# A change to a kernel

A Trainium2 kernel in raw Bass. Each change is traced through the code before it is run; then its result is given, and at the end why.

## The inputs

The reference program's inputs, by name, type and shape:

~~~text
x: float32 [8, 128, 256]
ctx_2048: float32 [8, 128, 256]
g_xattn: float32 [2]
g_ffn: float32 [2]
L0_xattn_ln_w: float32 [256]
L0_xattn_ln_b: float32 [256]
L0_xattn_wq: float32 [2048, 256]
L0_xattn_wq_scale: float32 []
L0_xattn_q_in_scale: float32 [256]
L0_xattn_wqx: float32 [2048, 256]
L0_xattn_wqx_scale: float32 []
L0_xattn_qx_in_scale: float32 [256]
L0_xattn_wk: float32 [1024, 256]
L0_xattn_wk_scale: float32 []
L0_xattn_k_in_scale: float32 [256]
L0_xattn_wv: float32 [1024, 256]
L0_xattn_wv_scale: float32 []
L0_xattn_v_in_scale: float32 [256]
L0_xattn_w_kv_x: float32 [2048, 256]
L0_xattn_qln_w: float32 [128]
L0_xattn_qln_b: float32 [128]
L0_xattn_kln_w: float32 [128]
L0_xattn_kln_b: float32 [128]
L0_xattn_qxln_w: float32 [128]
L0_xattn_qxln_b: float32 [128]
L0_xattn_kxln_w: float32 [128]
L0_xattn_kxln_b: float32 [128]
L0_xattn_wproj: float32 [256, 4096]
L0_xattn_proj_w_scale: float32 []
L0_xattn_proj_in_scale: float32 []
L0_xattn_proj_smooth: float32 [4096]
L0_ffn_Wg: float32 [8, 256]
L0_ffn_W1: float32 [8, 176, 256]
L0_ffn_W2: float32 [8, 176, 256]
L0_ffn_W3: float32 [8, 256, 176]
L1_xattn_WQ: float32 [128, 128]
L1_xattn_WK: float32 [128, 128]
L1_xattn_WV: float32 [128, 128]
L1_ffn_gate_weight: float32 [8, 256]
L1_ffn_wi: float32 [8, 256, 1024]
L1_ffn_wo: float32 [8, 1024, 256]
~~~

## The kernel

This version passes the check below. Parts that the changes do not touch are left out, as marked.

~~~python
import concourse.bass as bass
from concourse import mybir
from contextlib import ExitStack
F32 = mybir.dt.float32
F32R = mybir.dt.float32r
BF16 = mybir.dt.bfloat16
U16 = mybir.dt.uint16
U32 = mybir.dt.uint32
ALU = mybir.AluOpType
ACT = mybir.ActivationFunctionType
AX = mybir.AxisListType
P = 128
NB, DM = 8, 256
KD = DM // P
# ... lines 15 to 24 left out
TB = 512
NBLK, TPB = NB * P // TB, TB // P
E1, I1, CAP = 8, 1024, 160
NI = I1 // P
# ... lines 29 to 31 left out
def flamingo(nc, x_in, ctxT_in, params_in, wqkv_in, wkvx_in, wproj_in, ident_in, w12_in, w3_in, wg_in, sel_in,
             table_in, ctx_in, wqkv1_in, gw_in, wiwo_in, out):
    es = ExitStack()
    with es:
# ... lines 36 to 38 left out
        def wait(eng, s, value):
            if isinstance(value, int) and value <= 0:
                return
            eng.wait_ge(s, value)
        top = [(nc.sbuf_base + 63) // 64 * 64]
        def place(name, shape, dt, at=None):
            size = 1
            for n in shape[1:]:
                size *= n
            size = (size * (2 if dt in (BF16, U16) else 4) + 31) // 32 * 32
            if at is None:
                at = top[0]
                top[0] += size
            return nc.alloc_sbuf_tensor_at(name, list(shape), dt, offset=at)
        X = place("X", [P, NB, DM], F32)
        ctx_at = top[0]
        CTXT = place("CTXT", [P, NB, KD, P], F32)
        ident = place("ident", [P, P], F32)
        prm = place("prm", [P, NPARAM], F32)
        col, at = {}, 0
# ... lines 59 to 70 left out
        region1_end = slot_wp = top[0]
# ... lines 72 to 103 left out
        PS = es.enter_context(nc.psum_tensor("PS", [P, 8, 512], F32))
        as4 = lambda bank: PS[:, bank].rearrange("p (j s) -> p j s", j=4)
        pP, pTq, pTk, pS, pPT, pO, pF = PS[:, 0:2], PS[:, 2], PS[:, 3], as4(4), as4(5), as4(6), PS[:, 7]
        at = region1
        def over(name, shape, dt=F32):
            nonlocal at
            size = 1
            for n in shape[1:]:
                size *= n
            t = place(name, shape, dt, at=at)
            at += (size * (2 if dt in (BF16, U16) else 4) + 31) // 32 * 32
            return t
# ... lines 116 to 121 left out
        slot_rest = at
        SLOT = 4 * (KD * I1 + NI * DM)
# ... lines 124 to 129 left out
        at = region2
        N = over("N", [P, NB, DM])
        NT = over("NT", [P, KD, NB * P])
# ... lines 133 to 137 left out
        st8 = over("st8", [P, NB, 6])
        sm8 = over("sm8", [P, 10, NB])
        WG = over("WG", [P, KD, E0])
        GW = over("GW", [P, KD, E1])
# ... lines 142 to 150 left out
        tri = over("tri", [P, P], BF16)
        ones = over("ones", [P, P], BF16)
        oh16 = over("oh16", [P, NB, 8], BF16)
        idx = over("idx", [P, NB], U32)
        rel = over("rel", [P, E1, NB])
        WQ1 = over("WQ1", [P, 3, P])
        work_at = at
        NTH = over("NTH", [P, KD, NB * P], F32R)
        NTL = over("NTL", [P, KD, NB * P], F32R)
        WTE = over("WTE", [16, NB * P], F32R)
        SEL = over("SEL", [16, HID], F32R)
        selraw_at = at
        sA = over("sA", [P, 2, TB])
        tB = over("tB", [P, 2, TB])
        hh = over("hh", [P, 2, TB])
        assert at <= nc.sbuf_usable_end, at
        selraw = place("selraw", [16, HID], F32, at=selraw_at)
        CTX = place("CTX", [P, NB, DM], F32, at=ctx_at)
        at = work_at
        CS = over("CS", [P, 2, DM])
        CV = over("CV", [P, 2, DM])
        QK = over("QK", [P, 2, 2, DM])
        VT = over("VT", [P, 2, 2, P])
        pr = over("pr", [P, 2, 3, P])
        prT = over("prT", [P, 2, 3, P])
# ... lines 176 to 188 stand in the diff
        eout = nc.dram_tensor("eout", [E1 * CAP, DM], F32, kind="Internal").ap()
        prm_in = sem("prm_in")
        x_in_s = [sem(f"x_in{i}") for i in range(2)]
        ctx_in_s = [sem(f"ctx_in{i}") for i in range(2)]
# ... lines 193 to 199 left out
        (ln_stats, n1_done, n2_done, lnT_done,
         qi_y, qi_clip, qi_and, qi_m, qi_t, xq_done, res_done) = [
            sem(n) for n in ("ln_stats", "n1_done", "n2_done", "lnT_done", "qi_y", "qi_clip", "qi_and", "qi_m",
# ... lines 203 to 209 left out
        MARKS = ("sums", "diff", "d2", "scaled", "var", "eps", "rstd")
        h_marks, ln_marks = [[sem(f"{kind}_{m}") for m in MARKS] for kind in ("heads", "ln")]
        hstd, ln_rstd = h_marks[-1], ln_marks[-1]
        MEAN, RSTD = 4, 8
        norm5_done, nbias_done, negative_done = sem("norm5_done"), sem("nbias_done"), sem("negative_done")
        LATER = 2 * NB
# ... lines 216 to 220 left out
        Z = {n: sem(n) for n in names}
# ... lines 222 to 224 left out
        ln_done, routing = sem("ln8_done"), sem("routing")
        first_T_done, out_done = sem("first_T_done"), sem("out_done")
        LAG_NORM, LAG_T, LAG_S, LAG_EXP, LAG_PT, LAG_O, LAG_ROUND, LAG_F = 1, 2, 3, 4, 5, 6, 7, 8
        def schedule(eng, step):
            for g in range(G):
                step(0, g, 0)
            with eng.Fori(1, NB - 1) as b:
                for g in range(G):
                    step(b, g, 1)
            for g in range(G):
                step(NB - 1, g, 2)
            for g in range(LAG_F):
                step(NB, g, 3)
        def unit(b, g, lag, kind):
            if kind == 0 and g < lag or kind == 3 and g >= lag:
# ... lines 240 to 254 stand in the diff
            sp.dma_start(prm[:, :], params_in).then_inc(prm_in, 16)
            sp.dma_start(ident[:, :], ident_in).then_inc(Z["ident_in_s"], 16)
            sp.dma_start(X[:, 0, :], x_in[0]).then_inc(x_in_s[0], 16)
            sp.dma_start(CTXT[:, 0], ctxT_in[:, 0]).then_inc(ctx_in_s[0], 16)
            n = 0
            for g in range(G):
# ... lines 261 to 267 left out
                if g == 0:
                    sp.dma_start(X[:, 1:NB, :], x_in[1:NB].rearrange("b p d -> p b d")).then_inc(x_in_s[1], 16)
                    sp.dma_start(CTXT[:, 1:NB], ctxT_in[:, 1:NB]).then_inc(ctx_in_s[1], 16)
            def expert_weights(e):
                sp.dma_start(WI[e][:, :, :], wiwo_in[e, :, 0:KD * I1].rearrange("p (k i) -> p k i", k=KD))\
                    .then_inc(wiwo_in_s[e], 16)
                sp.dma_start(WO[e][:, :, :], wiwo_in[e, :, KD * I1:].rearrange("p (c o) -> p c o", c=NI))\
                    .then_inc(wiwo_in_s[e], 16)
            sp.wait_ge(P_done, NB * G)
            for k in range(KD):
                sp.dma_start(W12[:, k], w12_in[:, k]).then_inc(Z["w12_in_s"], 16)
            sp.dma_start(W3[:, :, :], w3_in).then_inc(Z["w3_in_s"], 16)
            expert_weights(0)
            expert_weights(1)
            sp.wait_ge(res_done, NB + 1)
            sp.dma_start(WG[:, :, :], wg_in).then_inc(Z["wg_in_s"], 16)
            sp.dma_start(selraw[:, :], sel_in).then_inc(Z["sel_in_s"], 16)
            sp.dma_start(table[:, :], table_in).then_inc(Z["table_in_s"], 16)
            sp.dma_start(GW[:, :, :], gw_in).then_inc(Z["gw_in_s"], 16)
            sp.dma_start(WQ1[:, :, :], wqkv1_in).then_inc(Z["wqkv1_in_s"], 16)
            sp.dma_start(CTX[:, :, :], ctx_in.rearrange("b p d -> p b d")).then_inc(Z["ctx1_in_s"], 16)
            expert_weights(2)
            sp.wait_ge(Z["w12h"], KD)
            sp.wait_ge(Z["w12l"], KD)
            expert_weights(3)
            sp.wait_ge(Z["y_done"], NBLK * NJ + 2)
            for e in range(4, 7):
                expert_weights(e)
            sp.wait_ge(Z["E_done"], 1)
            expert_weights(7)
            for e in range(E1):
                sp.wait_ge(Z["eo_ev"], e + 1)
                sp.dma_start(eout[CAP * e:CAP * e + CAP].rearrange("(h r) o -> r h o", h=2), EO[:, e % 2])\
                    .then_inc(eo_out[e % 2], 16)
            for i in range(NB):
                sp.wait_ge(Z["fin_done"], i + 1)
                sp.dma_start(out[i], X[:, i, :]).then_inc(out_done, 16)
            sp.wait_ge(out_done, 16 * NB)
        @block.gpsimd
        def _(pool):
# ... lines 308 to 311 left out
            def mean_rstd(u, rows, stats, n, kind, ready, marks, negative=None):
                hsums, hdiff, hd2, hscaled, hvar, heps, hrstd = marks
                const = lambda i, m: consts[:, i:i + m, 0:n]
                tt = nc.gpsimd.tensor_tensor
                pool.wait_ge(ready, u + 1)
                tt(rows(3, 1), stats(1, 1), stats(4, 1), ALU.subtract).then_inc(hdiff, 1)
                tt(rows(0, 2), stats(1, 2), stats(4, 2), ALU.add).then_inc(hsums, 1)
                pool.wait_ge(hdiff, u + 1)
                tt(rows(2, 1), rows(3, 1), rows(3, 1), ALU.mult).then_inc(hd2, 1)
                pool.wait_ge(hsums, u + 1)
                pool.wait_ge(hd2, u + 1)
                tt(rows(4, 3), rows(0, 3), const(2 + 3 * kind, 3), ALU.mult).then_inc(hscaled, 1)
                if negative is not None:
                    tt(negative, rows(0, 1)[:, 0, n - 1:n], consts[:, 0, 0:1], ALU.mult).then_inc(negative_done, 1)
                pool.wait_ge(hscaled, u + 1)
                tt(rows(7, 1), rows(5, 1), rows(6, 1), ALU.add).then_inc(hvar, 1)
                pool.wait_ge(hvar, u + 1)
                tt(rows(9, 1), rows(7, 1), const(1, 1), ALU.add).then_inc(heps, 1)
                pool.wait_ge(heps, u + 1)
                tt(rows(8, 1), rows(9, 1), const(0, 1), ALU.pow).then_inc(hrstd, 1)
# ... lines 332 to 340 left out
            def batch_rstd(c, j):
                mean_rstd(2 * c + j, lambda i, m: lsm[:, j, i:i + m].unsqueeze(2),
                          lambda i, m: lst[:, j, i:i + m].unsqueeze(2), 1, 1, ln_stats, ln_marks)
            batch_rstd(0, 0)
            batch_rstd(0, 1)
            def step(b, g, kind):
                if kind == 0 and g < 4:
                    nc.gpsimd.dma_start(WP[:, 2 * g:2 * g + 2], wproj_in[:, 2 * g:2 * g + 2]).then_inc(wp_in[g], 16)
                at = unit(b, g, LAG_NORM, kind)
                if at:
                    heads(at[0], at[1] % 2)
# ... lines 352 to 372 stand in the diff
            for i in range(NB):
                nc.gpsimd.indirect_dma_start(out=GR[:, i, :], out_offset=None, in_=eout,
                                             in_offset=bass.IndirectOffsetOnAxis(ap=idx[:, i:i + 1], axis=0),
                                             bounds_check=E1 * CAP - 1, oob_is_err=False).then_inc(gathered, 16)
        @block.scalar
        def _(act):
# ... lines 379 to 382 left out
            def split_high(n):
                g, k = divmod(n, KD)
                act.wait_ge(stage_in[n % 3], 16 * (n // 3 + 1))
                for t, (a, b) in enumerate(((0, 256), (256, 384), (384, 512), (512, 768))):
                    last = nc.scalar.activation(WH[:, g, k, a:b], stage[:, n % 3, a:b], ACT.Identity,
                                                scale=wsc[:, t * KD + k:t * KD + k + 1])
                last.then_inc(wh_done, 1)
            def evacuate_projection(u, g):
# ... lines 391 to 395 left out
                nc.scalar.activation(V[:, g], pP[:, :, 384:512], ACT.Identity).then_inc(evP_done, 1)
# ... lines 397 to 403 left out
            def evacuate_queries(u, g):
                wait(act, S_done, u - 1)
                act.wait_ge(T_done, u + 1)
                for j in range(2):
                    last = nc.scalar.activation(QT[:, g % 2, 2 * j:2 * j + 2].rearrange("p j s -> p (j s)"),
                                                pTq[:, 256 * j:256 * j + 256], ACT.Identity,
                                                scale=qaff[:, 2 * j:2 * j + 1], bias=qaff[:, 2 * j + 1:2 * j + 2])
                last.then_inc(evTq_done, 1)
            def evacuate_keys(u, g):
                wait(act, S_done, u - 1)
                for j, name in enumerate(("k", "kx")):
                    last = nc.scalar.activation(KT[:, g % 2, j], pTk[:, P * j:P * j + P], ACT.Identity,
                                                scale=param(name + "_w"), bias=param(name + "_b"))
                last.then_inc(evTk_done, 1)
            def normalise_last(u, g):
                wait(act, T_done, u - 1)
                act.wait_ge(nbias_done, u + 1)
                nc.scalar.activation(nrm[:, g % 2, 5], raw[:, g % 2, 1, 2 * DH:3 * DH], ACT.Identity,
                                     scale=sm[:, g % 2, RSTD, 5:6], bias=nbias[:, g % 2, 1:2]).then_inc(norm5_done, 1)
            def prep_lnT(c):
                wait(act, qi_y, c)
                for k in range(KD):
                    last = nc.scalar.activation(lnT[:, k], pTk[:, 256 + P * k:256 + P * k + P], ACT.Identity,
                                                scale=param("ln_w", k), bias=param("ln_b", k))
                last.then_inc(lnT_done, 1)
            def out_scale(u, g):
                wait(act, cat_done, u - 1)
                act.wait_ge(O_done, u + 1)
                for j in range(4):
                    last = nc.scalar.activation(cy[:, g % 2, P * j:P * j + P], pO[:, j], ACT.Identity,
                                                scale=rsm[:, 4 * g + j:4 * g + j + 1])
                last.then_inc(co_y, 1)
            def evacuate_probs(u, g):
                wait(act, O_done, u - 1)
                act.wait_ge(PT_done, u + 1)
                nc.scalar.activation(PT[:, g % 2], pPT[:, :, :], ACT.Identity).then_inc(evPT_done, 1)
# ... lines 440 to 445 left out
            def step(b, g, kind):
                if kind == 0 and g + 1 < G:
                    for k in range(KD):
                        split_high((g + 1) * KD + k)
                ev, ex, o, t, pt = (unit(b, g, lag, kind) for lag in (0, LAG_EXP, LAG_O, LAG_T, LAG_PT))
                if o:
                    out_scale(o[0], o[1])
                if ex:
                    exponentials(ex[0], ex[1])
                if pt:
                    evacuate_probs(pt[0], pt[1])
                if ev:
                    evacuate_projection(ev[0], ev[1])
                if t:
                    evacuate_queries(t[0], t[1])
                    if kind < 2 and g == 3:
                        prep_lnT(b + 1)
                    evacuate_keys(t[0], t[1])
                hd = unit(b, g, LAG_NORM, kind)
                if hd:
                    normalise_last(hd[0], hd[1])
            schedule(act, step)
# ... lines 468 to 480 stand in the diff
            act.wait_ge(Z["gap_done"], 1)
            nc.scalar.activation(r8[:, 1], r8[:, 0], ACT.Exp).then_inc(Z["gap_exp"], 1)
            act.wait_ge(Z["sel_done"], 1)
            with act.Fori(0, NBLK) as blk:
                for j in range(NJ):
                    v = NJ * blk + j
# ... lines 487 to 519 stand in the diff
                wait(act, Z["H_done"], e - 1)
                act.wait_ge(Z["D_done"], e + 1)
                nc.scalar.activation(DT[:, e % 2], PS[:, 0, 0:KD * CAP].rearrange("p (k c) -> p k c", k=KD),
                                     ACT.Identity).then_inc(Z["dt_ev"], 1)
            def outputs_out(e):
                wait(act, Z["Y_done"], e - 1)
                act.wait_ge(Z["E_done"], e + 1)
                nc.scalar.activation(ET[:, e % 2], PS[:, 4, 0:KD * CAP].rearrange("p (k c) -> p k c", k=KD),
                                     ACT.Identity).then_inc(Z["et_ev"], 1)
# ... lines 529 to 541 left out
        def _(dve):
            dve.wait_ge(prm_in, 16)
            nc.vector.reciprocal(rsc[:, :], param("in_scale")).then_inc(rsc_done, 1)
# ... lines 545 to 548 left out
            nc.vector.reciprocal(rsm[:, :], param("smooth")).then_inc(rsm_done, 1)
            nc.vector.tensor_scalar(qaff[:, 0:2], prm[:, col["q_w"][0]:col["q_b"][1]], DH ** -0.5, None, ALU.mult)\
                .then_inc(res_done, 1)
# ... lines 552 to 554 left out
            nc.vector.scalar_tensor_tensor(gate[:, 4:5], gate[:, 0:1], param("proj_in"), param("proj_w"),
                                           ALU.mult, ALU.mult).then_inc(gate_done, 1)
            def prep_stats(c):
                wait(dve, n1_done, c)
                dve.wait_ge(x_in_s[0 if isinstance(c, int) and c == 0 else 1], 16)
                nc.vector.bn_stats(lst[:, 0], X[:, c, :]).then_inc(ln_stats, 1)
            def prep_norm1(c):
# ... lines 562 to 565 left out
                nc.vector.bn_stats(lst[:, 1], n12[:, 0]).then_inc(ln_stats, 1)
# ... lines 567 to 570 left out
            def clip(y, done):
                nc.vector.tensor_scalar(y, y, FP8_MAX, -FP8_MAX, ALU.min, ALU.max).then_inc(done, 1)
            def exponent(y, m, clip_done, done, n):
                dve.wait_ge(clip_done, n)
                nc.vector.tensor_scalar(m.bitcast(U16), y.bitcast(U16), 0x7F80, None, ALU.bitwise_and)\
                    .then_inc(done, 1)
            def magic(m, and_done, done, n):
                dve.wait_ge(and_done, n)
                nc.vector.tensor_scalar(m.bitcast(U16), m.bitcast(U16), float(0x3C80), float(0x0240), ALU.max, ALU.add)\
                    .then_inc(done, 1)
            def add_magic(y, m, m_done, done, n):
                dve.wait_ge(m_done, n)
                nc.vector.tensor_tensor(y, y, m, ALU.add).then_inc(done, 1)
            def prep_scale(c):
                dve.wait_ge(lnT_done, c + 1)
                dve.wait_ge(rsc_done, 1)
                nc.vector.tensor_tensor(qy[:, :].rearrange("p (t k s) -> p t k s", t=4, k=KD),
                                        lnT[:, :, :].unsqueeze(1).broadcast_to([P, 4, KD, P]),
                                        rsc[:, :].rearrange("p (t k) -> p t k", t=4).unsqueeze(3)
                                        .broadcast_to([P, 4, KD, P]), ALU.mult).then_inc(qi_y, 1)
# ... lines 591 to 611 left out
            def maxima(u, g):
                wait(dve, exp_done, u - 1)
                dve.wait_ge(S_done, u + 1)
                nc.vector.tensor_reduce(nmax[:, g % 2], pS[:, :, :], AX.X, ALU.max, negate=True).then_inc(max_done, 1)
# ... lines 616 to 634 left out
            def out_finish(u, g):
                wait(dve, F_done, u - 1)
                dve.wait_ge(co_t, u + 1)
                nc.vector.tensor_tensor(CAT[:, g % 2].rearrange("p j s -> p (j s)"), cy[:, g % 2], cm[:, :],
                                        ALU.subtract).then_inc(cat_done, 1)
# ... lines 640 to 648 left out
            def step(b, g, kind):
                if kind in (1, 2) and g == 0:
                    prep_finish(b)
                mx, co, hd = (unit(b, g, lag, kind) for lag in (LAG_EXP, LAG_ROUND, LAG_NORM))
                if hd:
                    head_stats(hd[0], hd[1])
                if mx:
                    maxima(mx[0], mx[1])
                if co:
                    n, y = co[0] + 1, cy[:, co[1] % 2]
                    dve.wait_ge(co_y, n)
                    clip(y, co_clip)
                    exponent(y, cm[:, :], co_clip, co_and, n)
                    magic(cm[:, :], co_and, co_m, n)
                if kind < 2 and g in PREP:
                    PREP[g](b + 1)
                if kind == 0 and g + 1 < G:
                    for k in range(KD):
                        split_low((g + 1) * KD + k)
                if co:
                    add_magic(y, cm[:, :], co_m, co_t, n)
                if mx:
                    dve.wait_ge(exp_done, mx[0] + 1)
                    nc.vector.reciprocal(rinv[:, mx[1] % 2], psum_[:, mx[1] % 2]).then_inc(rinv_done, 1)
                if co:
                    out_finish(co[0], co[1])
                if mx:
                    probs_norm(mx[0], mx[1])
                if hd:
                    head_norm(hd[0], hd[1])
                f = unit(b, g, LAG_F, kind)
                if f and f[1] == G - 1:
                    dve.wait_ge(F_done, f[0] + 1)
                    dve.wait_ge(gate_done, 1)
# ... lines 683 to 698 stand in the diff
                counts[name] = total[0]
                return routing, 1
            def after(name):
# ... lines 702 to 704 left out
            tt = nc.vector.tensor_tensor
            def best(u):
                dve.wait_ge(Z["scores_done"], u + 1)
# ... lines 708 to 712 left out
                last.then_inc(*step_of("top_done"))
                dve.wait_ge(*after("top_done"))
                for i in range(NB):
                    last = nc.vector.max_index(ix8[:, i], mx8[:, i], sc8[:, i])
# ... lines 717 to 723 stand in the diff
            dve.wait_ge(Z["nt_raw"], 1)
            for m in range(4):
                k, blk = divmod(m, 2)
                dve.wait_ge(Z["nt_hi"], m + 1)
                last = tt(NTL[:, k, TB * blk:TB * blk + TB], NT[:, k, TB * blk:TB * blk + TB],
                          NTH[:, k, TB * blk:TB * blk + TB].bitcast(F32), ALU.subtract)
            last.then_inc(Z["nt_lo"], 1)
            best(0)
            tt(r8[:, 0], mx8[:, :, 1], mx8[:, :, 0], ALU.subtract).then_inc(Z["gap_done"], 1)
# ... lines 733 to 740 left out
            nc.vector.reciprocal(r8[:, 3], r8[:, 2]).then_inc(*step_of("gap_p1"))
            dve.wait_ge(*after("gap_p1"))
            tt(r8[:, 4], r8[:, 3], r8[:, 1], ALU.mult).then_inc(*step_of("gap_p2"))
# ... lines 744 to 749 left out
            tt(w8[:, :, :], oh8[:, 0], oh8[:, 1], ALU.add).then_inc(*step_of("w_done"))
# ... lines 751 to 754 left out
            tt(w8p[:, :, 1], w8[:, :, :], w8h[:, :, :].bitcast(F32), ALU.subtract).then_inc(Z["w_parts"], 1)
# ... lines 756 to 764 left out
            nc.vector.memset(r8[:, 7], 0.0).then_inc(Z["x2_done"], 1)
            dve.wait_ge(gate_done, 1)
            with dve.Fori(0, NBLK) as blk:
                for j in range(NJ):
                    v = NJ * blk + j
                    dve.wait_ge(Z["silu_done"], v + 1)
                    dve.wait_ge(Z["hh_done"], v + 1)
                    tt(tB[:, j % 2], sA[:, j % 2], PS[:, 2 + j % 2], ALU.mult).then_inc(Z["tb_done"], 1)
                    dve.wait_ge(Z["y_done"], v + 1)
                    dve.wait_ge(Z["tb_done"], v + 3)
                    tt(hh[:, j % 2], tB[:, j % 2], PS[:, 4 + j % 2], ALU.mult).then_inc(Z["hh_done"], 1)
                dve.wait_ge(Z["y_done"], NJ * blk + NJ + 2)
                for i in range(TPB):
                    xi = X[:, TPB * blk + i, :]
# ... lines 779 to 788 stand in the diff
                       tcol["mask"].rearrange("p (j s) -> p j s", j=3), ALU.add).then_inc(Z["masked"], 1)
                    dve.wait_ge(Z["masked"], b + 1)
# ... lines 791 to 817 stand in the diff
                .then_inc(*step_of("oh_done"))
            tt(oh8[:, 0], sc8[:, :, :], bc(mx8[:, :, 0], [P, NB, 8]), ALU.subtract).then_inc(Z["l_sub"], 1)
            dve.wait_ge(*after("oh_done"))
            nc.vector.tensor_copy(oh16[:, :, :], oh8[:, 1]).then_inc(Z["oh_b"], 1)
            dve.wait_ge(Z["l_exp"], 1)
            nc.vector.tensor_reduce(r8[:, 0], oh8[:, 0], AX.X, ALU.add).then_inc(*step_of("l_sum"))
            dve.wait_ge(*after("l_sum"))
            nc.vector.reciprocal(r8[:, 1], r8[:, 0]).then_inc(*step_of("l_prob"))
            dve.wait_ge(Z["ranks_done"], 1)
            tt(w8[:, :, :], oh8[:, 1], PS[:, 5, 0:NB * 8].rearrange("p (i e) -> p i e", i=NB), ALU.mult)\
                .then_inc(*step_of("rk_mul"))
            dve.wait_ge(*after("rk_mul"))
            nc.vector.tensor_reduce(r8[:, 2], w8[:, :, :], AX.X, ALU.add).then_inc(*step_of("rk_sum"))
            dve.wait_ge(*after("rk_sum"))
            nc.vector.tensor_scalar(r8[:, 3], r8[:, 2], float(CAP), None, ALU.is_le).then_inc(*step_of("rk_keep"))
# ... lines 833 to 836 left out
            tt(r8[:, 5], r8[:, 4], r8[:, 3], ALU.mult).then_inc(*step_of("rk_a"))
            tt(r8[:, 6], r8[:, 1], r8[:, 3], ALU.mult).then_inc(*step_of("rk_b"))
            dve.wait_ge(*after("rk_a"))
            tt(rel[:, :, :], r8[:, 5].unsqueeze(1).broadcast_to([P, E1, NB]),
               bc(tcol["slot0"], [P, E1, NB]), ALU.subtract).then_inc(*step_of("rel_done"))
            nc.vector.tensor_scalar(r8[:, 7], r8[:, 5], 1.0, 0.0, ALU.subtract, ALU.max).then_inc(*step_of("rk_c"))
            dve.wait_ge(*after("rk_b"))
            nc.vector.tensor_scalar(r8[:, 2], r8[:, 6], gate[:, 3:4], None, ALU.mult).then_inc(*step_of("wgt_done"))
# ... lines 845 to 847 left out
            def one_hot(e):
                wait(dve, Z["D_done"], e - 1)
                tt(OH[:, e % 2], tcol["iota_cap"].unsqueeze(1).broadcast_to([P, NB, CAP]),
                   bc(rel[:, e], [P, NB, CAP]), ALU.is_equal).then_inc(Z["OH_done"], 1)
# ... lines 852 to 864 left out
            for i in range(NB):
                nc.vector.scalar_tensor_tensor(X[:, i, :], GR[:, i, :], r8[:, 2, i:i + 1], X[:, i, :],
                                               ALU.mult, ALU.add).then_inc(Z["fin_done"], 1)
        @block.tensor
        def _(pe):
            mm = nc.tensor.matmul
# ... lines 871 to 926 left out
            def output(u, g, b):
                pe.wait_ge(cat_done, u + 1)
                if g == 0:
                    pe.wait_ge(res_done, b + 1)
# ... lines 931 to 935 left out
            def step(b, g, kind):
                f, o, t, pt, p, s = (unit(b, g, lag, kind) for lag in (LAG_F, LAG_O, LAG_T, LAG_PT, 0, LAG_S))
                if o:
                    values(o[0], o[1])
                if pt:
                    transpose_probs(pt[0], pt[1])
                if f:
                    output(*f)
                if p:
                    project(*p)
                if t:
                    transpose_heads(t[0], t[1], b, kind, g)
# ... lines 948 to 971 stand in the diff
                                           w8p[:, i].rearrange("p a e -> p (a e)"), ident[:, :])
                if i == 0:
                    last.then_inc(Z["y_done"], 2)
# ... lines 975 to 979 left out
            def hidden(v, blk, j):
# ... lines 981 to 990 left out
            def mixed(v, j):
                pe.wait_ge(Z["hh_done"], v + 3)
                for i in range(TPB):
                    last = mm(PS[:, 6 + i // 2, DM * (i % 2):DM * (i % 2) + DM], hh[:, j % 2, P * i:P * i + P], W3[:, j],
                              start=(j == 0 and i % 2 == 0), stop=(j == NJ - 1), skip_group_check=True)
                last.then_inc(Z["y_done"], 1)
            with pe.Fori(0, NBLK) as blk:
                hidden(NJ * blk, blk, 0)
                for j in range(NJ):
                    if j + 1 < NJ:
                        hidden(NJ * blk + j + 1, blk, j + 1)
                    if j == 0:
# ... lines 1003 to 1043 stand in the diff
            mm(PS[:, 5, 0:NB * 8], tri[:, :], flat, start=True, stop=False)
# ... lines 1045 to 1051 stand in the diff
                for k in range(KD):
                    for i in range(NB):
                        for T in (TL, TH):
                            last = mm(PS[:, 0, CAP * k:CAP * k + CAP], T[:, i, P * k:P * k + P], OH[:, e % 2, i],
                                      start=(i == 0 and T is TL), stop=(i == NB - 1 and T is TH))
                last.then_inc(Z["D_done"], 1)
            def up(e):
# ... lines 1059 to 1061 left out
                for c in range(NI):
# ... lines 1063 to 1146 left out
~~~

## The check

Each version is built for the chip and then run in the instruction-level simulator with its race detector on. The run must end, and the outputs must be finite and agree with the reference within bounds. A version can fail by a data race, a semaphore race, a deadlock, NaN or inf, wrong values, a read of memory that it has not written, or a refusal by the build. The simulator fills memory that was never written with NaN and refuses most reads of bytes that still belong to an earlier tile. The race detector takes semaphore waits and drains, with what follows from them, as order. Queue order serves between TensorE's matmuls and transposes, except in the row-tile case below; on another engine it does not order a compute instruction's write after an earlier compute instruction's read, whatever the distance. It also counts as data races, when nothing orders them, two engines on one PSUM bank and 32-partition quadrant, reads included; two matmuls from different row tiles of one tiling mode into one bank and quadrant; and two Pool instructions in which different Q7 cores both read or both write the same 16 partitions, the cores being counted from each operand's start partition. A wait on an engine's compute instruction covers its earlier compute instructions. Most reads of SBUF or PSUM bytes last written under another tensor's name are refused, padding included.

## Change 1, to the kernel above

~~~diff
--- before.py
+++ after.py
@@ -176,13 +176,15 @@
         nm1 = over("nm1", [P, 2, 2])
         sm1 = over("sm1", [P, 2, 2])
         ri1 = over("ri1", [P, 2, 2])
-        at = work_at
         TH = over("TH", [P, NB, DM], F32R)
         TL = over("TL", [P, NB, DM], F32R)
+        DT = over("DT", [P, 2, KD, CAP])
+        ET = over("ET", [P, 2, KD, CAP])
+        assert at <= nc.sbuf_usable_end, at
+        split_at, at = at - 4 * (2 * NB * DM + 4 * KD * CAP), work_at
         OH = over("OH", [P, 2, NB, CAP], F32R)
-        DT = over("DT", [P, 2, KD, CAP])
         HM = over("HM", [P, NI, CAP])
-        ET = over("ET", [P, 2, KD, CAP])
+        assert at <= split_at, (at, split_at)
         EO = place("EO", [HALF, 2, 2, DM], F32, at=ctx_at)
         assert at <= nc.sbuf_usable_end, at
         GR = place("GR", [P, NB, DM], F32, at=region2 + 4 * NB * DM)
@@ -240,15 +242,12 @@
                 return None
             ub = b if g >= lag else b - 1
             return G * b + (g - lag), (g - lag) % G, ub
-        LAG1 = 4
-        def schedule1(eng, step):
-            for n in range(LAG1):
-                step(n, n % 2, lambda lag, n=n: n >= lag)
-            with eng.Fori(LAG1 // 2, NB // 2) as pair:
-                for r in range(2):
-                    step(2 * pair + r, r, lambda lag: True)
-            for n in range(NB, NB + LAG1):
-                step(n, n % 2, lambda lag, n=n: n - lag < NB)
+        LAG_SC, LAG_SM, LAG_VT, LAG_PV, LAG_N3, LAG_G3 = 1, 2, 3, 4, 5, 6
+        def schedule1(step):
+            for n in range(NB + LAG_G3):
+                step(n, lambda lag, n=n: n - lag if 0 <= n - lag < NB else None)
+        PARTS = [range(NB), range(TPB), range(TPB, NB)] + [range(b, b + 1) for b in range(NB)]
+        FIRST_N3 = 3
         block = es.enter_context(nc.Block())
         @block.sync
         def _(sp):
@@ -352,21 +351,29 @@
                 if kind < 2 and g < 2:
                     batch_rstd(b + 1, g)
             schedule(pool, step)
-            def ln8(u):
-                mean_rstd(LATER + u, lambda i, m: sm8[:, i:i + m], lambda i, m: st8[:, :, i:i + m]
-                          .rearrange("p n f -> p f n"), NB, 1, ln_stats, ln_marks)
-            ln8(0)
-            ln8(1)
+            def part_rstd(u):
+                t0, t1 = PARTS[u][0], PARTS[u][-1] + 1
+                mean_rstd(LATER + u, lambda i, m: sm8[:, i:i + m, t0:t1], lambda i, m: st8[:, t0:t1, i:i + m]
+                          .rearrange("p n f -> p f n"), t1 - t0, 1, ln_stats, ln_marks)
+            part_rstd(0)
             pool.wait_ge(Z["ctx1_in_s"], 16)
-            def step1(n, r, live):
-                if live(0):
-                    wait(pool, Z["qkv_done"], n - 1)
-                    nc.gpsimd.tensor_copy(CS[:, r], CTX[:, n, :]).then_inc(Z["cs_done"], 1)
-                if live(2):
-                    wait(pool, Z["val_done"], n - 3)
-                    nc.gpsimd.tensor_copy(CV[:, r], CTX[:, n - 2, :]).then_inc(Z["cv_done"], 1)
-            schedule1(pool, step1)
-            ln8(2)
+            def context_for(b, buffer, used, done):
+                wait(pool, used, b - 1)
+                nc.gpsimd.tensor_copy(buffer[:, b % 2], CTX[:, b, :]).then_inc(done, 1)
+            context_for(0, CS, Z["qkv_done"], Z["cs_done"])
+            context_for(1, CS, Z["qkv_done"], Z["cs_done"])
+            part_rstd(1)
+            part_rstd(2)
+            def step1(n, live):
+                if 1 <= n and n + 1 < NB:
+                    context_for(n + 1, CS, Z["qkv_done"], Z["cs_done"])
+                b = live(LAG_SM)
+                if b is not None:
+                    context_for(b, CV, Z["val_done"], Z["cv_done"])
+                b = live(LAG_PV)
+                if b is not None:
+                    part_rstd(FIRST_N3 + b)
+            schedule1(step1)
             pool.wait_ge(Z["idx_done"], 1)
             for r in range(2):
                 pool.wait_ge(eo_out[r], 16 * (E1 // 2))
@@ -468,13 +475,11 @@
             act.wait_ge(Z["w12_in_s"], 16 * KD)
             for k in range(KD):
                 nc.scalar.activation(W12H[:, k], W12[:, k], ACT.Identity).then_inc(Z["w12h"], 1)
-            def transposed(u):
-                act.wait_ge(Z["n_T"], u + 1)
-                for m in range(4):
-                    k, blk = divmod(m, 2)
-                    last = nc.scalar.activation(NT[:, k, TB * blk:TB * blk + TB], PS[:, m], ACT.Identity)
-                last.then_inc(Z["nt_raw"], 1)
-            transposed(0)
+            act.wait_ge(Z["n_T"], 1)
+            for m in range(4):
+                k, blk = divmod(m, 2)
+                last = nc.scalar.activation(NT[:, k, TB * blk:TB * blk + TB], PS[:, m], ACT.Identity)
+            last.then_inc(Z["nt_raw"], 1)
             for m in range(4):
                 k, blk = divmod(m, 2)
                 nc.scalar.activation(NTH[:, k, TB * blk:TB * blk + TB], PS[:, m], ACT.Identity).then_inc(Z["nt_hi"], 1)
@@ -487,33 +492,39 @@
                     act.wait_ge(Z["tb_done"], v + 1)
                     act.wait_ge(Z["ab_done"], v + 1)
                     nc.scalar.activation(sA[:, j % 2], PS[:, j % 2], ACT.Silu).then_inc(Z["silu_done"], 1)
-            def step1(n, r, live):
-                if live(0):
-                    wait(act, Z["s1_done"], n - 1)
-                    act.wait_ge(Z["qkv_done"], n + 1)
-                    nc.scalar.activation(QK[:, r, 0], PS[:, 0, 0:DM], ACT.Identity, scale=P ** -0.5)
-                    nc.scalar.activation(QK[:, r, 1], PS[:, 0, DM:2 * DM], ACT.Identity).then_inc(Z["qk_ev"], 1)
-                if live(2):
-                    b, q = n - 2, r
+            def step1(n, live):
+                b = live(LAG_SM)
+                if b is not None:
+                    q = b % 2
                     act.wait_ge(Z["nmax1"], b + 1)
                     nc.scalar.activation(pr[:, q, 0], pr[:, q, 0], ACT.Exp, bias=nm1[:, q, 0:1],
                                          accum_out=sm1[:, q, 0:1])
                     nc.scalar.activation(pr[:, q, 1:3], pr[:, q, 1:3], ACT.Exp, bias=nm1[:, q, 1:2],
                                          accum_out=sm1[:, q, 1:2]).then_inc(Z["exp1"], 1)
-                if live(3):
-                    b, q = n - 3, 1 - r
+                b = live(LAG_VT)
+                if b is not None:
                     wait(act, Z["pv1"], b - 1)
+                    act.wait_ge(Z["t1_done"], b + 1)
+                    nc.scalar.activation(prT[:, b % 2], PS[:, 3, 0:3 * P].rearrange("p (j s) -> p j s", j=3),
+                                         ACT.Identity).then_inc(Z["evt1"], 1)
                     act.wait_ge(Z["val_done"], b + 1)
-                    nc.scalar.activation(VT[:, q], PS[:, 1, 0:DM].rearrange("p (c o) -> p c o", c=2), ACT.Identity)\
+                    nc.scalar.activation(VT[:, b % 2], PS[:, 1, 0:DM].rearrange("p (c o) -> p c o", c=2), ACT.Identity)\
                         .then_inc(Z["v_ev"], 1)
-                    act.wait_ge(Z["t1_done"], b + 1)
-                    nc.scalar.activation(prT[:, q], PS[:, 3, 0:3 * P].rearrange("p (j s) -> p j s", j=3), ACT.Identity)\
-                        .then_inc(Z["evt1"], 1)
-            schedule1(act, step1)
-            act.wait_ge(ln_done, 3)
-            for i in range(NB):
-                nc.scalar.activation(TH[:, i], N[:, i], ACT.Identity).then_inc(Z["th_done"], 1)
-            transposed(1)
+                b = live(0)
+                if b is not None:
+                    wait(act, Z["s1_done"], b - 1)
+                    act.wait_ge(Z["qkv_done"], b + 1)
+                    nc.scalar.activation(QK[:, b % 2, 0], PS[:, 0, 0:DM], ACT.Identity, scale=P ** -0.5)
+                    nc.scalar.activation(QK[:, b % 2, 1], PS[:, 0, DM:2 * DM], ACT.Identity).then_inc(Z["qk_ev"], 1)
+                b = live(LAG_N3)
+                if b is not None:
+                    act.wait_ge(ln_done, 2 * NB + b + 1)
+                    nc.scalar.activation(TH[:, b], N[:, b], ACT.Identity).then_inc(Z["th_done"], 1)
+                    act.wait_ge(Z["n_T"], b + 2)
+                    nc.scalar.activation(NT[:, :, P * b:P * b + P],
+                                         PS[:, 6, DM * (b % 2):DM * (b % 2) + DM].rearrange("p (k s) -> p k s", k=KD),
+                                         ACT.Identity).then_inc(Z["nt_raw"], 1)
+            schedule1(step1)
             act.wait_ge(Z["l_sub"], 1)
             nc.scalar.activation(oh8[:, 0], oh8[:, 0], ACT.Exp).then_inc(Z["l_exp"], 1)
             def tokens_out(e):
@@ -683,16 +694,15 @@
                     nc.vector.scalar_tensor_tensor(X[:, f[2], :], pF[:, 0:DM], gate[:, 4:5], X[:, f[2], :],
                                                    ALU.mult, ALU.add).then_inc(res_done, 1)
             schedule(dve, step)
-            def normalise(u, from_batch):
-                for i in range(NB):
-                    from_batch(i)
-                    last = nc.vector.bn_stats(st8[:, i], X[:, i, :])
-                last.then_inc(ln_stats, 1)
+            def tile_stats(u, i):
+                last = nc.vector.bn_stats(st8[:, i], X[:, i, :])
+                if i == PARTS[u][-1]:
+                    last.then_inc(ln_stats, 1)
+            def tile_norms(u):
                 dve.wait_ge(ln_rstd, LATER + u + 1)
-                for i in range(NB):
-                    last = nc.vector.tensor_scalar(N[:, i], X[:, i, :], sm8[:, MEAN, i:i + 1], sm8[:, RSTD, i:i + 1],
-                                                   ALU.subtract, ALU.mult)
-                last.then_inc(ln_done, 1)
+                for i in PARTS[u]:
+                    nc.vector.tensor_scalar(N[:, i], X[:, i, :], sm8[:, MEAN, i:i + 1], sm8[:, RSTD, i:i + 1],
+                                            ALU.subtract, ALU.mult).then_inc(ln_done, 1)
             counts, total = {}, [0]
             def step_of(name):
                 total[0] += 1
@@ -717,7 +727,10 @@
                 last.then_inc(*step_of("top_ix"))
                 dve.wait_ge(*after("top_ix"))
                 nc.vector.tensor_copy(ixf[:, :, :], ix8[:, :, 0:2]).then_inc(*step_of("ixf_done"))
-            normalise(0, lambda i: dve.wait_ge(res_done, i + 2))
+            for i in range(NB):
+                dve.wait_ge(res_done, i + 2)
+                tile_stats(0, i)
+            tile_norms(0)
             for k in range(KD):
                 dve.wait_ge(Z["w12h"], k + 1)
                 tt(W12L[:, k], W12[:, k], W12H[:, k].bitcast(F32), ALU.subtract).then_inc(Z["w12l"], 1)
@@ -779,10 +792,29 @@
                     last = nc.vector.scalar_tensor_tensor(xi, PS[:, 6 + i // 2, DM * (i % 2):DM * (i % 2) + DM],
                                                           gate[:, 2:3], xi, ALU.mult, ALU.add)
                 last.then_inc(Z["x2_done"], 1)
-            normalise(1, lambda i: dve.wait_ge(Z["x2_done"], i // TPB + 2))
-            def step1(n, r, live):
-                if live(1):
-                    b, q = n - 1, 1 - r
+                dve.wait_ge(Z["x2_done"], blk + 2)
+                for i in range(TPB):
+                    last = nc.vector.bn_stats(st8[:, TPB * blk + i], X[:, TPB * blk + i, :])
+                last.then_inc(ln_stats, 1)
+            tile_norms(1)
+            def step1(n, live):
+                if n == 1:
+                    tile_norms(2)
+                b = live(LAG_N3)
+                if b is not None:
+                    tile_norms(FIRST_N3 + b)
+                b = live(LAG_SM)
+                if b is not None:
+                    q = b % 2
+                    dve.wait_ge(Z["exp1"], b + 1)
+                    nc.vector.reciprocal(ri1[:, q], sm1[:, q]).then_inc(Z["rinv1"], 1)
+                    dve.wait_ge(Z["rinv1"], b + 1)
+                    nc.vector.tensor_scalar(pr[:, q, 0], pr[:, q, 0], ri1[:, q, 0:1], None, ALU.mult)
+                    nc.vector.tensor_scalar(pr[:, q, 1:3], pr[:, q, 1:3], ri1[:, q, 1:2], None, ALU.mult)\
+                        .then_inc(Z["pn1"], 1)
+                b = live(LAG_SC)
+                if b is not None:
+                    q = b % 2
                     wait(dve, Z["t1_done"], b - 1)
                     dve.wait_ge(Z["s1_done"], b + 1)
                     tt(pr[:, q], PS[:, 2, 0:3 * P].rearrange("p (j s) -> p j s", j=3),
@@ -791,27 +823,20 @@
                     nc.vector.tensor_reduce(nm1[:, q, 0:1], pr[:, q, 0], AX.X, ALU.max, negate=True)
                     nc.vector.tensor_reduce(nm1[:, q, 1:2], pr[:, q, 1:3], AX.XY, ALU.max, negate=True)\
                         .then_inc(Z["nmax1"], 1)
-                if live(2):
-                    b, q = n - 2, r
-                    dve.wait_ge(Z["exp1"], b + 1)
-                    nc.vector.reciprocal(ri1[:, q], sm1[:, q]).then_inc(Z["rinv1"], 1)
-                    dve.wait_ge(Z["rinv1"], b + 1)
-                    nc.vector.tensor_scalar(pr[:, q, 0], pr[:, q, 0], ri1[:, q, 0:1], None, ALU.mult)
-                    nc.vector.tensor_scalar(pr[:, q, 1:3], pr[:, q, 1:3], ri1[:, q, 1:2], None, ALU.mult)\
-                        .then_inc(Z["pn1"], 1)
-                if live(4):
-                    b = n - 4
+                b = live(LAG_PV)
+                if b is not None:
                     dve.wait_ge(Z["pv1"], b + 1)
                     nc.vector.scalar_tensor_tensor(X[:, b, :], PS[:, 5, 0:DM], gate[:, 1:2], X[:, b, :],
                                                    ALU.mult, ALU.add).then_inc(Z["x3_done"], 1)
-            schedule1(dve, step1)
-            normalise(2, lambda i: dve.wait_ge(Z["x3_done"], i + 1))
+                    dve.wait_ge(Z["x3_done"], b + 1)
+                    tile_stats(FIRST_N3 + b, b)
+                b = live(LAG_N3)
+                if b is not None:
+                    dve.wait_ge(Z["th_done"], b + 1)
+                    tt(TL[:, b], N[:, b], TH[:, b].bitcast(F32), ALU.subtract).then_inc(Z["tl_done"], 1)
             nc.vector.tensor_copy(tri[:, :], tcol["tri"])
             nc.vector.memset(ones[:, :], 1.0).then_inc(Z["tri_done"], 1)
-            for i in range(NB):
-                dve.wait_ge(Z["th_done"], i + 1)
-                last = tt(TL[:, i], N[:, i], TH[:, i].bitcast(F32), ALU.subtract)
-            last.then_inc(Z["tl_done"], 1)
+            schedule1(step1)
             best(1)
             dve.wait_ge(*after("ixf_done"))
             tt(oh8[:, 1], over_tiles(tcol["iota_e"]), bc(ixf[:, :, 0], [P, NB, 8]), ALU.is_equal)\
@@ -948,24 +973,23 @@
                 if s:
                     scores(s[0], s[1])
             schedule(pe, step)
-            def transpose_tokens(u, v):
-                pe.wait_ge(ln_done, u + 1)
-                for m in range(4):
-                    k, blk = divmod(m, 2)
-                    for i in range(4):
-                        last = nc.tensor.transpose(PS[:, m, P * i:P * i + P], N[:, 4 * blk + i, P * k:P * k + P],
-                                                   ident[:, :])
-                last.then_inc(Z["n_T"], 1)
-            def gate_scores(v, W, arrived):
-                pe.wait_ge(Z["nt_raw"], v + 1)
-                pe.wait_ge(arrived, 16)
-                for i in range(NB):
-                    for k in range(KD):
-                        last = mm(PS[:, 4, 8 * i:8 * i + 8], NT[:, k, P * i:P * i + P], W[:, k],
-                                  start=(k == 0), stop=(k == KD - 1))
-                last.then_inc(Z["scores_done"], 1)
-            transpose_tokens(0, 0)
-            gate_scores(0, WG, Z["wg_in_s"])
+            def gate_scores(i, W):
+                for k in range(KD):
+                    last = mm(PS[:, 4, 8 * i:8 * i + 8], NT[:, k, P * i:P * i + P], W[:, k],
+                              start=(k == 0), stop=(k == KD - 1))
+                if i == NB - 1:
+                    last.then_inc(Z["scores_done"], 1)
+            pe.wait_ge(ln_done, NB)
+            for m in range(4):
+                k, blk = divmod(m, 2)
+                for i in range(4):
+                    last = nc.tensor.transpose(PS[:, m, P * i:P * i + P], N[:, 4 * blk + i, P * k:P * k + P],
+                                               ident[:, :])
+            last.then_inc(Z["n_T"], 1)
+            pe.wait_ge(Z["nt_raw"], 1)
+            pe.wait_ge(Z["wg_in_s"], 16)
+            for i in range(NB):
+                gate_scores(i, WG)
             pe.wait_ge(Z["w_parts"], 1)
             for i in range(NB):
                 last = nc.tensor.transpose(PS[0:16, 5 + i // 4, P * (i % 4):P * (i % 4) + P],
@@ -1003,41 +1027,56 @@
                         pe.wait_ge(Z["x2_done"], blk + 1)
                     mixed(NJ * blk + j, j)
             pe.wait_ge(Z["wqkv1_in_s"], 16)
-            pe.wait_ge(ln_done, 2)
-            def step1(n, r, live):
-                if live(4):
-                    b, q = n - 4, r
+            def step1(n, live):
+                b = live(LAG_VT)
+                if b is not None:
+                    q = b % 2
+                    pe.wait_ge(Z["pn1"], b + 1)
+                    wait(pe, Z["evt1"], b)
+                    for j in range(3):
+                        last = nc.tensor.transpose(PS[:, 3, P * j:P * j + P], pr[:, q, j], ident[:, :])
+                    last.then_inc(Z["t1_done"], 1)
+                    pe.wait_ge(Z["cv_done"], b + 1)
+                    wait(pe, Z["v_ev"], b)
+                    for c in range(2):
+                        last = mm(PS[:, 1, P * c:P * c + P], CV[:, q, P * c:P * c + P], WQ1[:, 2], start=True, stop=True)
+                    last.then_inc(Z["val_done"], 1)
+                b = live(0)
+                if b is not None:
+                    pe.wait_ge(ln_done, NB + b + 1)
+                    pe.wait_ge(Z["cs_done"], b + 1)
+                    wait(pe, Z["qk_ev"], b)
+                    mm(PS[:, 0, 0:DM], WQ1[:, 0], N[:, b, :], start=True, stop=True)
+                    mm(PS[:, 0, DM:2 * DM], WQ1[:, 1], CS[:, b % 2], start=True, stop=True).then_inc(Z["qkv_done"], 1)
+                b = live(LAG_SC)
+                if b is not None:
+                    q = b % 2
+                    pe.wait_ge(Z["qk_ev"], b + 1)
+                    wait(pe, Z["masked"], b)
+                    mm(PS[:, 2, 0:P], QK[:, q, 1, 0:P], QK[:, q, 0, 0:P], start=True, stop=True)
+                    mm(PS[:, 2, P:3 * P], QK[:, q, 1, P:DM], QK[:, q, 0], start=True, stop=True).then_inc(Z["s1_done"], 1)
+                b = live(LAG_PV)
+                if b is not None:
+                    q = b % 2
                     pe.wait_ge(Z["evt1"], b + 1)
                     pe.wait_ge(Z["v_ev"], b + 1)
                     wait(pe, Z["x3_done"], b)
                     mm(PS[:, 5, 0:DM], VT[:, q, 0], prT[:, q, 0:2], start=True, stop=False)
                     mm(PS[:, 5, P:DM], VT[:, q, 1], prT[:, q, 2], start=False, stop=True).then_inc(Z["pv1"], 1)
-                if live(3):
-                    b, q = n - 3, 1 - r
-                    pe.wait_ge(Z["cv_done"], b + 1)
-                    wait(pe, Z["v_ev"], b)
-                    for c in range(2):
-                        last = mm(PS[:, 1, P * c:P * c + P], CV[:, q, P * c:P * c + P], WQ1[:, 2], start=True, stop=True)
-                    last.then_inc(Z["val_done"], 1)
-                    pe.wait_ge(Z["pn1"], b + 1)
-                    wait(pe, Z["evt1"], b)
-                    for j in range(3):
-                        last = nc.tensor.transpose(PS[:, 3, P * j:P * j + P], pr[:, q, j], ident[:, :])
-                    last.then_inc(Z["t1_done"], 1)
-                if live(0):
-                    pe.wait_ge(Z["cs_done"], n + 1)
-                    wait(pe, Z["qk_ev"], n)
-                    mm(PS[:, 0, 0:DM], WQ1[:, 0], N[:, n, :], start=True, stop=True)
-                    mm(PS[:, 0, DM:2 * DM], WQ1[:, 1], CS[:, r], start=True, stop=True).then_inc(Z["qkv_done"], 1)
-                if live(1):
-                    b, q = n - 1, 1 - r
-                    pe.wait_ge(Z["qk_ev"], b + 1)
-                    wait(pe, Z["masked"], b)
-                    mm(PS[:, 2, 0:P], QK[:, q, 1, 0:P], QK[:, q, 0, 0:P], start=True, stop=True)
-                    mm(PS[:, 2, P:3 * P], QK[:, q, 1, P:DM], QK[:, q, 0], start=True, stop=True).then_inc(Z["s1_done"], 1)
-            schedule1(pe, step1)
-            transpose_tokens(2, 1)
-            gate_scores(1, GW, Z["gw_in_s"])
+                b = live(LAG_N3)
+                if b is not None:
+                    pe.wait_ge(ln_done, 2 * NB + b + 1)
+                    pe.wait_ge(Z["nt_raw"], b + 1)
+                    for k in range(KD):
+                        at = DM * (b % 2) + P * k
+                        last = nc.tensor.transpose(PS[:, 6, at:at + P], N[:, b, P * k:P * k + P], ident[:, :])
+                    last.then_inc(Z["n_T"], 1)
+                b = live(LAG_G3)
+                if b is not None:
+                    pe.wait_ge(Z["nt_raw"], b + 2)
+                    gate_scores(b, GW)
+            pe.wait_ge(Z["gw_in_s"], 16)
+            schedule1(step1)
             pe.wait_ge(Z["oh_b"], 1)
             pe.wait_ge(Z["tri_done"], 1)
             flat = oh16[:, :, :].rearrange("p i e -> p (i e)")
@@ -1045,7 +1084,7 @@
             for d in range(1, NB):
                 last = mm(PS[:, 5, 8 * d:NB * 8], ones[:, :], flat[:, 0:8 * (NB - d)], start=False, stop=(d == NB - 1))
             last.then_inc(Z["ranks_done"], 1)
-            pe.wait_ge(Z["tl_done"], 1)
+            pe.wait_ge(Z["tl_done"], NB)
             def dispatch(e):
                 pe.wait_ge(Z["OH_done"], e + 1)
                 wait(pe, Z["dt_ev"], e)
~~~

### Trace

1. Hunks in order.
- Layout: TH, TL, DT and ET move behind `ri1`; OH and HM start at `work_at`, guarded by `split_at`.
- `schedule1`: the loop becomes straight Python, lags 0 to 6; `PARTS` has 3 + 8 entries.
- Pool: `ln8` becomes `part_rstd`; the CS copies for tiles 0 and 1 come between `part_rstd(0)` and `part_rstd(1)`; CV and later parts go into `step1`.
- ACT: the first transposed evacuation is inlined; `step1` is reordered and gains TH and NT per tile (bank 6).
- DVE: `tile_stats`/`tile_norms` per part; `ln_done` counts tiles; statistics go into the block loop; TL per tile, `tl_done` to 8.
- PE: `gate_scores` per tile; `ln_done` thresholds NB, NB+b+1 and 2*NB+b+1; per-tile transposes into bank 6; `tl_done` NB.

2. Layout arithmetic. From `work_at`: CS 2048, CV 2048, QK 4096, VT 2048, pr 3072, prT 3072 make 16384; nm1, sm1 and ri1 round to 32 each, so TH starts at 16480. TH and TL are 8192 each, DT and ET 2560 each; the end is 37984. The old tail was TH, TL, OH 10240, DT, HM 5120 and ET, which is 36864. Growth is 1120 bytes; the absolute end depends on left-out lines, so the total cannot be formed. `split_at` subtracts 4*(4096 + 1280) = 21504 from 37984, giving 16480, which is TH's start. OH + HM = 15360, below 16480, so the new assert holds.

3. Which bytes do CS and NTH hold? `work_at = at` is followed at once by `NTH = over("NTH", [P, KD, NB * P], F32R)`, then later `at = work_at` and `CS = over("CS", [P, 2, DM])`. So CS[:, 0] is bytes 0 to 1023 and CS[:, 1] is 1024 to 2047 from `work_at`. NTH[:, 0, 0:512] is exactly bytes 0 to 2047. CS may be written only when the MLP has finished with NTH, or an order must be given some other way.

4. What orders the old CS writes? The removed `ln8(1)` stood before `pool.wait_ge(Z["ctx1_in_s"], 16)`. It waited `ready` = `ln_stats` at LATER+2, which DVE raised only after `normalise(1, ...)` had waited on `x2_done` for both blocks. `x2_done` follows `y_done` of the block, hence the PE's MLP matmuls. That wait kept the CS copy behind every NTH access.

5. What orders the new first CS write? Pool runs `part_rstd(0)`, waiting `ln_stats` 17, which DVE posts at the end of `tile_stats(0, 7)`, before `tile_norms(0)` has run. Then it waits `ctx1_in_s` 16. SP issues that load after `sp.wait_ge(res_done, NB + 1)`, the end of the first attention; none of the SP waits before it mentions the MLP. Then `context_for(0, CS, Z["qkv_done"], Z["cs_done"])` calls `wait(pool, used, -1)`, and `wait` returns at once for a value of zero or less. For b = 1 the value is 0: again no wait. The copy `nc.gpsimd.tensor_copy(buffer[:, b % 2], CTX[:, b, :])` then writes CS[:, 0] and CS[:, 1].

6. What does ACT do in that span? It waits `n_T` 1, evacuates NT, then for m = 0 (k = 0, blk = 0) writes `NTH[:, k, TB * blk:TB * blk + TB]`, bytes 0 to 2047, with `nt_hi`. `n_T` comes from PE after `ln_done` NB, raised by `tile_norms(0)`, which waits Pool's `ln_rstd`. So `part_rstd(0)` precedes the NTH write, but the CS copies come after that increment on Pool and are not covered by it. Nor does Pool wait on `nt_hi`, `nt_lo` or `y_done`. Two engines write the same 2048 bytes with no semaphore between them in either direction.

7. Might a later wait order them backwards? If CS came first, ACT would have to learn of the copy, through `cs_done` or a later Pool increment; only PE's `step1` waits on `cs_done`, after the MLP, and Pool's next increments are those of `part_rstd(1)`, after block 0. If NTH came first, Pool would need `part_rstd(1)`, which is now below the two copies. The Trainium skill's overview states that the engines run in parallel, synchronise only through semaphores, and that unsynced access to the same memory is a hazard. The suspicion stands: a race on every schedule.

8. Which failure is met first? If the CTX load is quick, CS is written and ACT's NTH write of m = 0 is the second, unordered access. If it is slow, the CS copy lands after NTH is written. A read under the wrong name (PE reading NTH bytes last written as CS, or CS bytes last written as NTH) can only follow that second write. The write-write conflict precedes it in both cases.

9. Remaining places. CV copies sit at 2048 onwards, also inside NTH, but they start after `part_rstd(2)`, which waits `ln_stats` 19; DVE posts it in block 1 after `x2_done` 3, so `y_done` of both blocks has passed. That closes them.

10. Counts of `ln_stats`: 16 in the first phase, 1 for part 0, one per block, then 8; `part_rstd(3 + b)` waits 20 + b. `ln_done`: 8, then 4 + 4, then one per tile; PE's NB+b+1 for b = 0 is 9, and tiles 4 to 7 come in `tile_norms(2)` at n = 1 on DVE. They agree.

11. Deadlock, first trips: PE n = 0 needs `ln_done` 9 and `cs_done` 1; ACT then evacuates QK; DVE's scores at n = 1 need `s1_done` 1. Middle trip, b = 0: DVE at n = 4 does statistics, Pool at n = 4 the rstd, DVE at n = 5 the norms, ACT TH, then PE `nt_raw` 1 and transposes, then ACT `n_T` 2. Last: n = 13 runs only `gate_scores(7, GW)`, on `nt_raw` 9. No cycle appears.

12. Weighing: the layout assert and the counts hold; the one certain fault is the CS copy moved ahead of the wait that kept it behind NTH's use. The forecast is an unordered SBUF write-write pair between Pool and ACT, reported before any misnamed read.

Verdict before the run: it fails with a data race (chance of passing: 4 in 100).

### Result

The version failed with a data race.

~~~text
RaceCondition: Single-core race (core 0)
WRITE(NTH_130) without proper synchronization with prior op WRITE(CS_139) which is Pool instruction #713, but this WRITE is only synchronized with Pool instructions through #712.
Prior Instruction I-904 :  PL TensorCopy wait:S[ctx1_in_s]>=16 out=[dt.float32@CS_139_set:[[512, 128], [1, 256]]] in=[dt.float32@CTX_138_set:[[2048, 128], [1, 256]]]  update:S[cs_done]++1
Current Instruction I-1966 : ACT Activation out=[dt.float32r@NTH_130_set:[[2048, 128], [1, 512]]] in=[dt.float32@PS_set:[[4096, 128], [1, 512]], 0, 1, 0] func=ActivationFunctionType.Identity  update:S[nt_hi]++1
~~~

## Trying a fix

Steps 5 to 8 found it: Pool #713 is the first CS copy, still waiting only `ctx1_in_s`; ACT's NTH write knows Pool through #712. The copies need an order after both MLP blocks; `part_rstd(2)`, through `ln_stats` 19, supplies it for both buffers.

~~~diff
--- before.py
+++ after.py
@@ -361,8 +361,8 @@
                 wait(pool, used, b - 1)
                 nc.gpsimd.tensor_copy(buffer[:, b % 2], CTX[:, b, :]).then_inc(done, 1)
+            part_rstd(1)
+            part_rstd(2)
             context_for(0, CS, Z["qkv_done"], Z["cs_done"])
             context_for(1, CS, Z["qkv_done"], Z["cs_done"])
-            part_rstd(1)
-            part_rstd(2)
             def step1(n, live):
                 if 1 <= n and n + 1 < NB:
~~~

Pool now reaches both copies after `ln_stats` 19, which DVE posts after `y_done` of both blocks, so NTH's writers and readers are finished. Neither part needs `cs_done`, so no cycle arises, and no count or byte moves. What remains is a second fault hidden behind the first, in left-out lines or in the reordered per-tile pipeline; buffer reuse there traces clean, which leaves passing likely. Chance of passing: 85 in 100.

The patched version passed the check.

The run confirms that the fault is gone and no second one shows; the patched version was not run on a chip. The patch cures it and gives up the overlap of the first two CS copies with the MLP. "The copies need an order after both MLP blocks" is likely too strong: CS fills only `NTH[:, 0, 0:512]`, block 0's columns. Between `part_rstd(1)` and `part_rstd(2)` would likely do; `hidden` is left out.

## Why change 1 failed

The rule is in the Trainium skill's overview: engines order only through semaphores, and unsynced access to the same memory is a hazard. Before the change, the wait inside `ln8(1)` stood above the copies and kept them behind the PE's use of NTH. A chip could lose tile 0's context or corrupt NTH (not run).

The trace in hindsight. Steps 3 to 6 decided it: shared bytes 0 to 2047, the `wait` that vanishes at -1 and 0, and the lost wait for `ln_stats` 18. Recounted: 16480, 37984, 36864, 21504 and 15360 bytes, waits 17, 19 and 20 + b, `ln_done` 9, `nt_raw` 9. The result settles step 8's branch: CS was written first, and the NTH write was the access refused. The trace named no second fault, and the patched version passed. Step 7's claim that only PE's `step1` waits on `cs_done` covers printed lines only; the message bears out the missing order for this pair.

To carry over. When a change hoists a copy above a wait, list what that wait also ordered: buffers overlaid at the same base may have been kept apart by it alone, and a helper that skips non-positive values leaves the first trips unguarded.
